# A change to a kernel

A Trainium2 kernel in raw Bass. Each change is traced through the code before it is run; then its result is given, and at the end why.

## The kernel

This version passes the check below. Parts that the changes do not touch are left out, as marked.

~~~python
from contextlib import ExitStack
import concourse.bass as bass
from concourse import mybir
F32 = mybir.dt.float32
F16 = mybir.dt.float16
I32 = mybir.dt.int32
ALU = mybir.AluOpType
ACT = mybir.ActivationFunctionType
X = mybir.AxisListType.X
P = 128
EPS = 1e-5
def decoder_layer(nc, x, ctx_768, W_qkv, b_qkv, W_out, b_out, Wq, Wkv, Wproj, bproj,
                  gate_w, ln_gamma, ln_beta, fc1s, b1s, fc2s, b2s, out):
    B, N, C = x.shape
    L, E = ctx_768.shape[1:]
    H = 16
    DH = C // H
    DK = Wq.shape[1] // H
    T = B * N
    ROWS = H * N
    TILES = ROWS // P
    KP = 125
    KC = L // KP
# ... lines 24 to 29 stand in the diff
    TT = T // CAP
    REP = P // NE
    ROUNDS = 7
    SCALE = float(DK) ** -0.5
    ATT = float(C) ** -0.5
    HALF = T // 2
    ctx = ExitStack()
    with ctx:
        def sb(name, shape, dt=F32):
            return ctx.enter_context(nc.sbuf_tensor(name, shape, dt))
        def sem(name):
# ... lines 41 to 48 stand in the diff
        headmask = sb("headmask", [P, H])
        tri = sb("tri", [CAP, CAP], F16)
        ones16 = sb("ones16", [CAP, CAP], F16)
        onesrow = sb("onesrow", [1, CAP])
        block = sb("block", [P, P], F16)
# ... lines 54 to 70 left out
        def at_first(name, shape, dt=F32):
            return first_space.enter_context(nc.sbuf_tensor(name, shape, dt))
# ... lines 73 to 85 left out
        oT = oT_space.enter_context(nc.sbuf_tensor("oT", [E, B, ROWS], F32))
        early_space = ExitStack()
        def early(name, shape, dt=F32):
            return early_space.enter_context(nc.sbuf_tensor(name, shape, dt))
# ... lines 90 to 95 left out
        xT = early("xT", [C, N])
# ... lines 97 to 104 left out
        arec = early("arec", [P, TILES])
        aT = early("aT", [N, ROWS])
        ao = early("ao", [N, C])
        aoT = early("aoT", [C, N])
        x1Thi = early("x1Thi", [C, N], F16)
# ... lines 110 to 130 stand in the diff
        fc2T = sb("fc2T", [P, NE * FC, C])
        G = sb("G", [CAP, TT, NE, CAP], F16)
        th = sb("th", [P, T])
        vals = sb("vals", [P, T])
        mge = sb("mge", [P, T], F16)
# ... lines 136 to 176 left out
        ld_x, ld_wq, ld_wkv, ld_qkv, ld_bias, ld_wproj, ld_small, ld_ffn, ld_late = (sem("ld_" + n) for n in (
            "x", "wq", "wkv", "qkv", "bias", "wproj", "small", "ffn", "late"))
        ld_ctx = [sem("ld_ctx0"), sem("ld_ctx1")]
        stored = sem("stored")
        passed = sem("passed")
        const_ready = sem("const_ready")
        wT_full = sem("wT_full")
        wT_ready = sem("wT_ready")
        mu_full = sem("mu_full")
        mu_ready = sem("mu_ready")
        mlo_ready = sem("mlo_ready")
        misc_full = [sem("misc_full0"), sem("misc_full1")]
        stats_done, aggr_done, eps_done, rstd_done, norm_done = ([sem(n + str(k)) for k in range(2)] for n in (
            "stats_done", "aggr_done", "eps_done", "rstd_done", "norm_done"))
        xT_ready, qkv_ready, amax_ready, es_ready, ep_ready, asum_ready, arec_ready, en_ready = (sem(n) for n in (
            "xT_ready", "qkv_ready", "amax_ready", "es_ready", "ep_ready", "asum_ready", "arec_ready", "en_ready"))
        aT_ready, ao_ready, aoT_ready, x1_ready = (sem(n) for n in ("aT_ready", "ao_ready", "aoT_ready", "x1_ready"))
        qT_ready, qblk_ready, arec_scaled, x1Thi_ready, x1Tlo_ready = (sem(n) for n in (
# ... lines 195 to 204 stand in the diff
        def wait(eng, s, val):
# ... lines 206 to 212 stand in the diff
                "c0": (cTlo_ready, 3, 1), "c1": (cTlo_ready, 3, 2), "c2": (cTlo_ready, 3, 3),
                "q0": (qlo_ready, 2, 1), "q1": (qlo_ready, 2, 2)}
        def stage(name):
            k = int(name in USES[1])
            return (k, USES[k].index(name)) if name in USES[k] else (None, None)
        def wait_full(eng, p, h, name):
            k, n = stage(name)
            eng.wait_ge(misc_full[k], count(p, h, len(USES[k]), n + 1))
        def wait_bank_read(eng, p, h, name):
            k, n = stage(name)
            s, per, off = READ[USES[k][n - 1]]
# ... lines 224 to 234 stand in the diff
        LD_LATE = 5 * 16
        LD_FFN = 2 * 16
        AGGR3 = 4 + 2 * TT
# ... lines 238 to 271 left out
        def _(sp):
            sp.dma_start(xin[:, :, :], x.rearrange("b n c -> n b c")).then_inc(ld_x, 16)
            sp.dma_start(wq[:, :], Wq).then_inc(ld_wq, 16)
            sp.dma_start(wkv[:, :], Wkv).then_inc(ld_wkv, 16)
            sp.dma_start(wqkv[:, :], W_qkv).then_inc(ld_qkv, 16)
            sp.dma_start(cf[0][:, :, :], ctx_768[0].rearrange("(p c) e -> p c e", p=KP)).then_inc(ld_ctx[0], 16)
            sp.dma_start(cf[1][:, :, :], ctx_768[1].rearrange("(p c) e -> p c e", p=KP)).then_inc(ld_ctx[1], 16)
            sp.dma_start(wproj[:, :, :], Wproj.rearrange("(a p) c -> p a c", p=P)).then_inc(ld_wproj, 16)
            sp.wait_ge(mu_ready, 8)
            sp.dma_start(fc1[:, :, :], fc1s.rearrange("e (f p) c -> p (e f) c", p=P)).then_inc(ld_ffn, 16)
            sp.dma_start(fc2[:, :, :], fc2s.rearrange("e c f -> c e f")).then_inc(ld_ffn, 16)
            def load_context(s, b):
                sp.dma_start(cf[s][:, :, :], ctx_768[b].rearrange("(p c) e -> p c e", p=KP)).then_inc(ld_ctx[s], 16)
            with sp.Fori(1, B // 2) as p:
                for h in range(2):
# ... lines 287 to 293 stand in the diff
            sp.dma_start(bet[:, :], ln_beta.partition_broadcast(CAP)).then_inc(ld_late, 16)
            sp.dma_start(b2r[:, :, :], b2s.unsqueeze(0)).then_inc(ld_late, 16)
            o = out.rearrange("b n c -> (b n) c").rearrange("(j t) c -> t j c", t=CAP)
            for g in range(2):
                sp.wait_ge(f_dve, OUT_READY[g])
                sp.dma_start(o[:, 4 * g:4 * g + 4, :], res[:, 4 * g:4 * g + 4, :]).then_inc(stored, 16)
            sp.wait_ge(stored, 32)
        @blk.gpsimd
        def _(pool):
# ... lines 303 to 340 left out
            def rstd(p, h, k):
                pool.wait_ge(aggr_done[k], count(p, h, 1, 1))
                pass_wait(pool)
                pool.tensor_scalar(ve[k][:, :], mv[k][:, 1:2], EPS, None, ALU.add).then_inc(eps_done[k], 1)
                pool.wait_ge(eps_done[k], count(p, h, 1, 1))
                pool.tensor_tensor(rs[k][:, :], ve[k][:, :], neghalf[0:N, 0:1], ALU.pow).then_inc(rstd_done[k], 1)
            def bc(ap, shape, axis):
                return ap.unsqueeze(axis).to_broadcast(shape)
            def mask_q(p, h):
                pool.wait_ge(qT_ready, count(p, h, 1, 1))
                pool.tensor_tensor(qblk[:, :, :], bc(qT[:, :], [C, H, N], 1), bc(headmask[:, :], [C, H, N], 2),
                                   ALU.mult).then_inc(qblk_ready, 1)
            def soften(p, h):
                pool.wait_ge(arec_scaled, count(p, h, 1, 1))
                pool.tensor_tensor(en[:, :, :], ep[:, :, :], bc(arec[:, :], [P, TILES, N], 2),
# ... lines 356 to 389 stand in the diff
                half(p, 0)
                half(p, 1)
            half(B // 2 - 1, 0, last=True)
            def f_rstd(n, after):
                pool.wait_ge(f_dve, after)
                pool.tensor_scalar(fve[:, :], fmv[:, :, 1], EPS, None, ALU.add).then_inc(f_pool, 1)
# ... lines 396 to 404 left out
            pool.tensor_tensor(y1[:, :, :], y1[:, :, :], bet[:, :].unsqueeze(1).to_broadcast([CAP, TT, C]),
                               ALU.add).then_inc(f_pool, 1)
# ... lines 407 to 409 left out
            pool.tensor_tensor(ylo[:, :, :], y1[:, :, :], yhi[:, :, :], ALU.subtract).then_inc(f_pool, 1)
        @blk.tensor
        def _(pe):
            def prep(name, p, h):
# ... lines 414 to 431 left out
                elif name in ("PT0", "PT1"):
                    pe.wait_ge(en_ready, count(p, h, 1, 1))
                    pass_wait(pe)
                    first = 0 if name == "PT0" else 4
# ... lines 436 to 461 left out
                else:
                    pe.wait_ge(x1Tlo_ready, count(p, h, 1, 1))
                    first = 0 if name == "q0" else H // 2
                    for k in range(H // 2):
                        o = m[0:E, k * N:(k + 1) * N]
                        pe.matmul(o, Mhi[:, first + k, :], x1Thi[:, :], start=True, stop=False)
# ... lines 468 to 547 stand in the diff
                        c = (4 * g + a) * P
                        ins = pe.transpose(bank[g][:, a * P:(a + 1) * P], wq[:, c:c + P], ident[:, :])
                    else:
# ... lines 551 to 561 left out
            def make_u(g):
                if g == 0:
                    pe.wait_ge(wT_ready, 6)
                    pe.wait_ge(ld_wproj, 16)
                if g >= 2:
                    pe.wait_ge(mu_ready, g - 1)
                    pe.wait_ge(mlo_ready, g - 1)
                for k in range(4):
                    a, q = 4 * (g // 2) + k, g % 2
                    ins = pe.matmul(bank[U_BANK[g]][0:E, k * P:(k + 1) * P], wvT[q * DK:(q + 1) * DK, a, :],
                                    wproj[q * DK:(q + 1) * DK, a, :], start=True, stop=True)
                ins.then_inc(mu_full, 1)
# ... lines 574 to 593 left out
            prep("PV", 0, 0)
            prep("c0", 0, 0)
            make_u(1)
            prep("aoT", 0, 0)
# ... lines 598 to 635 stand in the diff
                                    oT[:, g * B // 2:(g + 1) * B // 2, k * N:(k + 1) * N],
                                    start=(k == 0), stop=(k == H - 1))
                done(ins)
# ... lines 639 to 662 left out
            def turn_weights(g):
                if g >= 2:
                    pe.wait_ge(f_act, WT0 + g - 1)
                for a in range(4):
                    if g < NE:
                        src = fc1[:, 4 * g + a, :]
                    else:
                        src = fc2[:, g - NE, a * P:(a + 1) * P]
# ... lines 671 to 763 left out
        def _(act):
# ... lines 765 to 774 left out
            def copy(o, i):
                return act.activation(o, i, ACT.Copy)
            def turn_weight(g):
# ... lines 778 to 781 left out
                else:
                    w = wkT if g < 4 else wvT
                    copy(w[:, 4 * (g % 2):4 * (g % 2) + 4, :], b[:, :, 0:E]).then_inc(wT_ready, 1)
# ... lines 785 to 790 left out
            def make_u(g):
                act.wait_ge(mu_full, g + 5)
                copy(U[:, heads(g), :], bank[U_BANK[g]][0:E, :].rearrange("p (a k) -> p a k", k=P)).then_inc(mu_ready, 1)
            def prep(name, p, h):
                if name == "exp":
                    act.wait_ge(es_ready, count(p, h, 1, 1))
                    act.activation(ep[:, :, :], es[:, :, :], ACT.Exp).then_inc(ep_ready, 1)
                    return
                m = MISC[stage(name)[0]]
                wait_full(act, p, h, name)
                if name == "xT":
                    copy(xT[:, :], m[:, 0:N]).then_inc(xT_ready, 1)
                elif name == "x1T":
# ... lines 804 to 810 stand in the diff
                    copy(aT[:, 4 * P:ROWS], m[0:N, 0:ROWS - 4 * P]).then_inc(aT_ready, 1)
                elif name == "PV":
                    copy(ao[:, :], m[0:N, 0:C]).then_inc(ao_ready, 1)
                elif name == "aoT":
# ... lines 815 to 857 stand in the diff
            for g in range(2, 6):
                turn_weight(g)
            make_m(0)
            prep("exp", 0, 0)
# ... lines 862 to 865 left out
            prep("PT1", 0, 0)
            make_u(0)
            prep("PV", 0, 0)
            prep("c0", 0, 0)
# ... lines 870 to 898 stand in the diff
                act.wait_ge(f_pe, 6 + g)
                done(copy(xfT[:, g * HALF:(g + 1) * HALF], bank[4 + g][:, 0:HALF]))
            for g in range(2):
# ... lines 902 to 921 left out
        def _(dve):
            def bc(ap, shape, axis):
                return ap.unsqueeze(axis).to_broadcast(shape)
# ... lines 925 to 936 left out
            def prep(name, p, h):
                b = batch(p, h)
                k, _ = stage(name)
                if k is not None:
                    m = MISC[k]
                    wait_full(dve, p, h, name)
                if name == "stats1":
                    stats(xin[:, b, :], p, h, 0)
                elif name == "norm1":
                    norm(xin[:, b, :], p, h, 0)
                elif name == "qkv":
                    dve.tensor_scalar(qT[:, :], m[:, 0:N], bq[:, 0:1], None, ALU.add).then_inc(qT_ready, 1)
                    dve.tensor_scalar(kT[:, :], m[:, N:2 * N], bk[:, 0:1], None, ALU.add)
                    dve.tensor_tensor(v[:, :], m[0:N, P:2 * P], bv[:, :], ALU.add).then_inc(qkv_ready, 1)
                elif name == "S":
                    s = m[:, 0:TILES * N].rearrange("p (t n) -> p t n", n=N)
                    dve.tensor_reduce(amax[:, :], s, X, ALU.max, negate=True).then_inc(amax_ready, 1)
                    dve.wait_ge(amax_ready, count(p, h, 1, 1))
                    dve.tensor_tensor(es[:, :, :], s, bc(amax[:, :], [P, TILES, N], 2), ALU.add).then_inc(es_ready, 1)
                elif name == "soft":
                    dve.wait_ge(ep_ready, count(p, h, 1, 1))
                    dve.tensor_reduce(asum[:, :], ep[:, :, :], X, ALU.add).then_inc(asum_ready, 1)
                    dve.wait_ge(asum_ready, count(p, h, 1, 1))
                    dve.reciprocal(arec[:, :], asum[:, :]).then_inc(arec_ready, 1)
                    dve.wait_ge(arec_ready, count(p, h, 1, 1))
                    dve.tensor_scalar(arec[:, :], arec[:, :], ATT, None, ALU.mult).then_inc(arec_scaled, 1)
                elif name == "y":
                    dve.tensor_tensor(x1[:, b, :], m[0:N, 0:C], xin[:, b, :], ALU.add).then_inc(x1_ready, 1)
                    dve.wait_ge(x1_ready, count(p, h, 1, 1))
                    stats(x1[:, b, :], p, h, 1)
                elif name == "norm2":
                    norm(x1[:, b, :], p, h, 1)
                elif name in ("q0", "q1"):
# ... lines 970 to 1048 stand in the diff
            prep("norm1", 0, 0)
            dve.wait_ge(ld_bias, 48)
            def make_m(g):
                dve.wait_ge(mu_ready, g + 1)
                heads = slice(8 * (g // 2) + g % 2, 8 * (g // 2) + 8, 2)
                dve.scalar_tensor_tensor(Mlo[:, heads, :],
                                         bank[M_BANK[g]][:, :].rearrange("p (a k) -> p a k", k=P)[:, :, 0:E],
                                         SCALE, Mhi[:, heads, :], ALU.mult, ALU.subtract).then_inc(mlo_ready, 1)
# ... lines 1057 to 1061 left out
            make_m(1)
            make_m(2)
            prep("soft", 0, 0)
            make_m(3)
# ... lines 1066 to 1094 stand in the diff
                ins.then_inc(f_dve, 1)
                assert at is None or at == n[0], (at, n[0])
            def settle():
# ... lines 1098 to 1134 left out
            for r in range(ROUNDS):
# ... lines 1136 to 1139 left out
                done(dve.tensor_scalar(junk[:, :], vals[:, :], thr[:, 0:1], None, ALU.is_ge, ALU.add,
                                       accum_out=cnt[:, :]))
# ... lines 1142 to 1233 left out
~~~

## The check

Each version is built for the chip and then run in the instruction-level simulator with its race detector on. The run must end, and the outputs must be finite and agree with the reference within bounds. A version can fail by a data race, a semaphore race, a deadlock, NaN or inf, wrong values, a read of memory that it has not written, or a refusal by the build. The simulator fills memory that was never written with NaN and refuses most reads of bytes that still belong to an earlier tile. The race detector takes semaphore waits and drains, with what follows from them, as order. Queue order serves between TensorE's matmuls and transposes, except in the row-tile case below; on another engine it does not order a compute instruction's write after an earlier compute instruction's read, whatever the distance. It also counts as data races, when nothing orders them, two engines on one PSUM bank and 32-partition quadrant, reads included; two matmuls from different row tiles of one tiling mode into one bank and quadrant; and two Pool instructions in which different Q7 cores both read or both write the same 16 partitions, the cores being counted from each operand's start partition. A wait on an engine's compute instruction covers its earlier compute instructions. Most reads of SBUF or PSUM bytes last written under another tensor's name are refused, padding included.

## Change 1, to the kernel above

~~~diff
--- before.py
+++ after.py
@@ -24,6 +24,10 @@
     GROUPS = 3
     GB = KC // GROUPS
     GW = GB * KP
+    HALF_TILES = [4, 3]
+    HW = [P * n for n in HALF_TILES]
+    CHUNKS = 2 * KC
+    NMAX = TILES * GROUPS
     NE, F = fc1s.shape[:2]
     FC = F // P
     CAP = T // NE
@@ -41,8 +45,8 @@
             return ctx.enter_context(nc.semaphore(name))
         bank = [ctx.enter_context(nc.psum_tensor(f"bank{i}", [P, 512], F32)) for i in range(8)]
         SC = bank[0:3]
-        TP = bank[3:5]
-        ACC = bank[5]
+        MX = bank[3]
+        ACC = bank[4:6]
         MISC = bank[6:8]
         ident = sb("ident", [P, P])
         ident16 = sb("ident16", [P, P], F16)
@@ -110,21 +114,17 @@
         x1Tlo = early("x1Tlo", [C, N], F16)
         qT = early("qT", [C, N])
         cf = [early(f"cf{i}", [KP, KC, E]) for i in range(2)]
-        cs = [early(f"cs{i}", [KP, 2, KC, E], F16) for i in range(2)]
-        cT = [early(f"cT{i}", [E, 2, L], F16) for i in range(2)]
-        qhi = [early(f"qhi{i}", [E, ROWS], F16) for i in range(2)]
+        cs = [early(f"cs{i}", [KP, 2, KC, E + 1], F16) for i in range(2)]
+        cT = [early(f"cT{i}", [E + 1, 2, L], F16) for i in range(2)]
+        qhi = [early(f"qhi{i}", [E + 1, ROWS], F16) for i in range(2)]
         qlo = [early(f"qlo{i}", [E, ROWS], F16) for i in range(2)]
-        prob = [early(f"prob{i}", [P, L]) for i in range(2)]
-        pThi = [[early(f"pThi{k}_{i}", [KP, GB, P], F16) for i in range(2 if k < GROUPS - 1 else 1)]
-                for k in range(GROUPS)]
-        pTlo = [[early(f"pTlo{k}_{i}", [KP, GB, P], F16) for i in range(2 if k < GROUPS - 1 else 1)]
-                for k in range(GROUPS)]
-        mx3 = early("mx3", [P, GROUPS])
-        nmax = early("nmax", [P, 1])
-        sum3 = [early(f"sum3_{i}", [P, GROUPS]) for i in range(2)]
-        den = early("den", [P, 1])
-        rden = early("rden", [P, 1])
-        on = early("on", [P, E])
+        prob = [early(f"prob{i}", [KP, HW[0]]) for i in range(3)]
+        phi = [early(f"phi{i}", [KP, HW[0]], F16) for i in range(3)]
+        plo = [early(f"plo{i}", [KP, HW[0]], F16) for i in range(3)]
+        mx = early("mx", [P, TILES, GROUPS])
+        nmax = early("nmax", [P, TILES])
+        rden = early("rden", [P, HALF_TILES[0]])
+        on = [early(f"on{g}", [P, HALF_TILES[g], E]) for g in range(2)]
         early_space.close()
         oT_space.close()
         fc1T = sb("fc1T", [C, NE * FC, P])
@@ -195,10 +195,12 @@
             "qT_ready", "qblk_ready", "arec_scaled", "x1Thi_ready", "x1Tlo_ready"))
         qhi_ready, qlo_ready, cs_ready = (sem(n) for n in ("qhi_ready", "qlo_ready", "cs_ready"))
         cThi_ready, cTlo_ready = sem("cThi_ready"), sem("cTlo_ready")
-        sc_full, mx_done, nmax_ready, exp_done = (sem(n) for n in ("sc_full", "mx_done", "nmax_ready", "exp_done"))
-        tp_full, pThi_ready, pTlo_ready, pv_done = (sem(n) for n in ("tp_full", "pThi_ready", "pTlo_ready", "pv_done"))
-        den_ready, rden_ready, on_ready, oT_full, oT_ready = (sem(n) for n in (
-            "den_ready", "rden_ready", "on_ready", "oT_full", "oT_ready"))
+        ones_ready = sem("ones_ready")
+        mx_full, mx_done, nmax_ready, mxT_full, mxT_ready = (sem(n) for n in (
+            "mx_full", "mx_done", "nmax_ready", "mxT_full", "mxT_ready"))
+        sc_full, prob_ready, phi_ready, plo_ready, pv_done = (sem(n) for n in (
+            "sc_full", "prob_ready", "phi_ready", "plo_ready", "pv_done"))
+        rden_ready, on_ready, oT_full, oT_ready = (sem(n) for n in ("rden_ready", "on_ready", "oT_full", "oT_ready"))
         f_pe, f_dve, f_act, f_pool = (sem(n) for n in ("f_pe", "f_dve", "f_act", "f_pool"))
         def count(p, h, per, off):
             return p * (2 * per) + (h * per + off)
@@ -206,7 +208,7 @@
             if isinstance(val, int) and val <= 0:
                 return
             eng.wait_ge(s, val)
-        USES = [["xT", "qkv", "S", "PT0", "PT1", "c0", "c1"], ["PV", "aoT", "y", "x1T", "c2", "q0", "q1"]]
+        USES = [["xT", "qkv", "S", "PT0", "PT1", "c0", "c1", "c2"], ["PV", "aoT", "y", "x1T", "q0", "q1"]]
         READ = {"xT": (xT_ready, 1, 1), "qkv": (qkv_ready, 1, 1), "S": (es_ready, 1, 1),
                 "PT0": (aT_ready, 2, 1), "PT1": (aT_ready, 2, 2), "PV": (ao_ready, 1, 1),
                 "aoT": (aoT_ready, 1, 1), "y": (x1_ready, 1, 1), "x1T": (x1Tlo_ready, 1, 1),
@@ -224,11 +226,11 @@
             wait(eng, s, count(p, h, per, off if n >= 1 else off - per))
         def batch(p, h):
             return p * 2 + h
-        def tp_bank(h, t, k):
-            return TP[(3 * (h * TILES + t) + k) % 2]
-        def parts(h, t, k):
-            i = (h * TILES + t) % len(pThi[k])
-            return pThi[k][i], pTlo[k][i]
+        MAXIMA = [0] * 5 + [1, 1, 2, 1, 2, 1, 2, 1, 2, 1, 2, 1, 2, 1, 1] + [0] * 4
+        assert sum(MAXIMA) == NMAX and len(MAXIMA) == CHUNKS
+        def chunk(i):
+            g = i % 2
+            return i // 2, g, slice(g * HW[0], g * HW[0] + HW[g])
         M_BANK, U_BANK = [0, 1, 2, 3], [4, 5, 0, 1]
         CONSTS = 20
         LD_SMALL = 5 * 16
@@ -287,7 +289,7 @@
                     sp.wait_ge(cs_ready, count(p, h, 2, -2))
                     sp.wait_ge(cTlo_ready, count(p, h, GROUPS, -GROUPS))
                     load_context(h, p * 2 + h)
-            sp.wait_ge(oT_ready, B * TILES)
+            sp.wait_ge(oT_ready, 2 * B)
             for h in range(2):
                 sp.dma_start(x1p[h * N:(h + 1) * N, :, :], x1[:, h::2, :]).then_inc(ld_late, 16)
             sp.dma_start(gam[:, :], ln_gamma.partition_broadcast(CAP)).then_inc(ld_late, 16)
@@ -356,34 +358,37 @@
                                    ALU.mult).then_inc(en_ready, 1)
             def split_high(p, h):
                 pool.wait_ge(ld_ctx[h], (p + 1) * 16)
-                wait(pool, pv_done, count(p, h, TILES, -TILES))
+                wait(pool, pv_done, count(p, h, CHUNKS, -CHUNKS))
                 pass_wait(pool)
-                pool.tensor_copy(cs[h][:, 0, :, :], cf[h][:, :, :]).then_inc(cs_ready, 1)
+                pool.tensor_copy(cs[h][:, 0, :, 0:E], cf[h][:, :, :]).then_inc(cs_ready, 1)
             def split_low(p, h):
                 pool.wait_ge(cs_ready, count(p, h, 2, 1))
-                pool.tensor_tensor(cs[h][:, 1, :, :], cf[h][:, :, :], cs[h][:, 0, :, :],
+                pool.tensor_tensor(cs[h][:, 1, :, 0:E], cf[h][:, :, :], cs[h][:, 0, :, 0:E],
                                    ALU.subtract).then_inc(cs_ready, 1)
             def half(p, h, last=False):
                 np_, nh = (p, 1) if h == 0 else (p + 1, 0)
                 if not last:
                     rstd(p + 1, h, 0)
                 split_high(np_, nh)
-                rstd(np_, nh, 1)
+                split_low(np_, nh)
                 if not last:
                     mask_q(p + 1, h)
-                split_low(np_, nh)
-                if not last:
                     soften(p + 1, h)
+                    rstd(p + 1, h, 1)
             pool.wait_ge(const_ready, CONSTS)
             rstd(0, 0, 0)
             mask_q(0, 0)
             rstd(0, 1, 0)
+            for i in range(2):
+                pool.memset(cs[i][:, 0, :, E:E + 1], 1.0).then_inc(ones_ready, 1)
+                pool.memset(cT[i][E:E + 1, 0, :], 1.0).then_inc(ones_ready, 1)
             split_high(0, 0)
             soften(0, 0)
             split_low(0, 0)
             rstd(0, 0, 1)
             mask_q(0, 1)
             soften(0, 1)
+            rstd(0, 1, 1)
             half(0, 0)
             half(0, 1)
             with pool.Fori(1, B // 2 - 1) as p:
@@ -468,80 +473,87 @@
                         pe.matmul(o, Mhi[:, first + k, :], x1Tlo[:, :], start=False, stop=False)
                         ins = pe.matmul(o, Mlo[:, first + k, :], x1Thi[:, :], start=False, stop=True)
                 ins.then_inc(misc_full[stage(name)[0]], 1)
-            def scores(p, h, t, k):
-                if t == 0 and k == 0:
-                    pe.wait_ge(qlo_ready, count(p, h, 2, 2))
-                if t == 0:
-                    pe.wait_ge(cTlo_ready, count(p, h, GROUPS, k + 1))
-                wait(pe, exp_done, count(p, h, 3 * TILES, 3 * t + k - 2))
-                rows = slice(t * P, (t + 1) * P)
-                hi, lo = cT[h][:, 0, k * GW:(k + 1) * GW], cT[h][:, 1, k * GW:(k + 1) * GW]
-                o = SC[k][:, 0:GW]
-                pe.matmul(o, qhi[h][:, rows], hi, start=True, stop=False)
-                pe.matmul(o, qhi[h][:, rows], lo, start=False, stop=False)
-                pe.matmul(o, qlo[h][:, rows], hi, start=False, stop=True).then_inc(sc_full, 1)
-            def turn(p, h, t, k):
-                pe.wait_ge(exp_done, count(p, h, 3 * TILES, 3 * t + k + 1))
-                wait(pe, pTlo_ready, count(p, h, 3 * TILES, 3 * t + k - 1))
-                src = prob[(h * TILES + t) % 2]
-                for j in range(GB):
-                    c = (GB * k + j) * KP
-                    ins = pe.transpose(tp_bank(h, t, k)[0:KP, j * P:(j + 1) * P], src[:, c:c + KP], ident[:, :])
-                ins.then_inc(tp_full, 1)
-            def weigh(p, h, t, k):
-                s = h if t >= 0 else 1 - h
-                if t == 0 and k == 0:
+            def maximum(p, h, j):
+                t, k = j // GROUPS, j % GROUPS
+                if j == 0:
+                    pe.wait_ge(cTlo_ready, count(p, h, GROUPS, GROUPS))
+                    wait(pe, mxT_ready, count(p, h, 2, 0))
+                pe.wait_ge(qlo_ready, count(p, h, 2, 1 if (t + 1) * P <= HALF else 2))
+                wait(pe, mx_done, count(p, h, NMAX, j))
+                pe.matmul(MX[:, 0:GW], qhi[h][0:E, t * P:(t + 1) * P], cT[h][0:E, 0, k * GW:(k + 1) * GW],
+                          start=True, stop=True).then_inc(mx_full, 1)
+            def turn_maxima(p, h, g):
+                pe.wait_ge(nmax_ready, count(p, h, 1, 1))
+                wait(pe, mxT_ready, count(p, h, 2, g))
+                for a in range(HALF_TILES[g]):
+                    t = g * HALF_TILES[0] + a
+                    ins = pe.transpose(MX[0:1, a * P:(a + 1) * P], nmax[:, t:t + 1], ident[:, :])
+                ins.then_inc(mxT_full, 1)
+            def scores(p, h, i):
+                c, g, cols = chunk(i)
+                if i < 2:
+                    pe.wait_ge(mxT_ready, count(p, h, 2, g + 1))
+                wait(pe, phi_ready, count(p, h, CHUNKS, i - 2))
+                hi, lo = cT[h][:, 0, c * KP:(c + 1) * KP], cT[h][0:E, 1, c * KP:(c + 1) * KP]
+                o = SC[i % 3][0:KP, 0:HW[g]]
+                pe.matmul(o, hi, qhi[h][:, cols], start=True, stop=False)
+                pe.matmul(o, hi[0:E, :], qlo[h][:, cols], start=False, stop=False)
+                pe.matmul(o, lo, qhi[h][0:E, cols], start=False, stop=True).then_inc(sc_full, 1)
+            def weigh(p, h, i):
+                c, g, _ = chunk(i)
+                if i == 0:
                     pe.wait_ge(cs_ready, count(p, h, 2, 2))
-                if k == 0:
-                    wait(pe, oT_ready, count(p, h, TILES, t))
-                pe.wait_ge(pTlo_ready, count(p, h, 3 * TILES, 3 * t + k + 1))
-                o = ACC[:, 0:E]
-                pt = parts(h, t, k)
-                for j in range(GB):
-                    hi, lo = cs[s][:, 0, GB * k + j, :], cs[s][:, 1, GB * k + j, :]
-                    pe.matmul(o, pt[0][:, j, :], hi, start=(k == 0 and j == 0), stop=False)
-                    pe.matmul(o, pt[0][:, j, :], lo, start=False, stop=False)
-                    ins = pe.matmul(o, pt[1][:, j, :], hi, start=False, stop=(k == GROUPS - 1 and j == GB - 1))
-                if k == GROUPS - 1:
-                    ins.then_inc(pv_done, 1)
-            def turn_out(p, h, t):
-                pe.wait_ge(on_ready, count(p, h, TILES, t))
-                pe.transpose(ACC[0:E, P:2 * P], on[:, :], ident[:, :]).then_inc(oT_full, 1)
-            FIRST_STAGE = {(1, "c"): ["xT"], (2, "b"): ["qkv"], (3, "b"): ["S"], (5, "a"): ["PT0"], (5, "c"): ["PT1"],
-                           (6, "b"): ["PV", "c0"]}
-            SECOND_STAGE = {(0, "a"): ["aoT"], (0, "c"): ["c1", "y"], (2, "a"): ["x1T"], (2, "c"): ["c2"],
-                            (3, "c"): ["q0"], (4, "c"): ["q1"]}
-            def half(p, h, first=False, last=False, more_first=True):
+                if c == 0:
+                    wait(pe, oT_ready, count(p, h, 2, g - 1))
+                pe.wait_ge(plo_ready, count(p, h, CHUNKS, i + 1))
+                hi, lo = cs[h][:, 0, c, :], cs[h][:, 1, c, 0:E]
+                for a in range(HALF_TILES[g]):
+                    rows = slice(a * P, (a + 1) * P)
+                    o = ACC[g][:, a * P:a * P + E + 1]
+                    pe.matmul(o, phi[i % 3][:, rows], hi, start=(c == 0 and a == 0), stop=False, skip_group_check=True)
+                    pe.matmul(o[:, 0:E], phi[i % 3][:, rows], lo, start=False, stop=False, skip_group_check=True)
+                    ins = pe.matmul(o, plo[i % 3][:, rows], hi, start=False, stop=(c == KC - 1),
+                                    skip_group_check=True)
+                ins.then_inc(pv_done, 1)
+            def turn_out(p, h, g):
+                pe.wait_ge(on_ready, count(p, h, 2, g + 1))
+                g %= 2
+                for a in range(HALF_TILES[g]):
+                    ins = pe.transpose(ACC[g][0:E, a * P:(a + 1) * P], on[g][:, a, :], ident[:, :])
+                ins.then_inc(oT_full, 1)
+            FIRST_STAGE = {(5, "a"): ["xT"], (7, "a"): ["qkv"], (10, "a"): ["S"], (14, "a"): ["PT0"], (16, "a"): ["PT1"],
+                           (18, "a"): ["PV"], (20, "a"): ["aoT"], (22, "a"): ["y"], (22, "b"): ["c0"]}
+            SECOND_STAGE = {(0, "b"): ["c1"], (1, "a"): ["x1T"], (2, "a"): ["c2"], (3, "a"): ["q0"], (6, "a"): ["q1"]}
+            def half(p, h, last=False, more_first=True):
                 np_, nh = (p, 1) if h == 0 else (p + 1, 0)
-                def prepare(t, place):
-                    for name in FIRST_STAGE.get((t, place), []) if more_first else []:
+                j = 0
+                def prepare(i, place):
+                    for name in FIRST_STAGE.get((i, place), []) if more_first else []:
                         prep(name, p + 1, h)
-                    for name in SECOND_STAGE.get((t, place), []) if not last else []:
+                    for name in SECOND_STAGE.get((i, place), []) if not last else []:
                         prep(name, np_, nh)
-                for t in range(TILES):
-                    nxt = (p, h, t + 1) if t < TILES - 1 else (np_, nh, 0)
-                    before = not (first and t == 0)
-                    more = not (last and t == TILES - 1)
-                    if more:
-                        scores(*nxt, 0)
-                    if before:
-                        turn(p, h, t - 1, 2)
-                    if more:
-                        scores(*nxt, 1)
-                    turn(p, h, t, 0)
-                    if not (first and t < 2):
-                        turn_out(p, h, t - 1)
-                    prepare(t, "a")
-                    if more:
-                        scores(*nxt, 2)
-                    turn(p, h, t, 1)
-                    if before:
-                        weigh(p, h, t - 1, 0)
-                    prepare(t, "b")
-                    if before:
-                        weigh(p, h, t - 1, 1)
-                        weigh(p, h, t - 1, 2)
-                    prepare(t, "c")
+                for i in range(CHUNKS):
+                    if i + 2 < CHUNKS:
+                        scores(p, h, i + 2)
+                    elif not last:
+                        scores(np_, nh, i + 2 - CHUNKS)
+                    if i == 0 and not (isinstance(p, int) and p == 0 and h == 0):
+                        turn_out(p, h, -1)
+                    if i == CHUNKS - 1:
+                        turn_out(p, h, 0)
+                    prepare(i, "a")
+                    for m in range(0 if last else MAXIMA[i]):
+                        if m == 1:
+                            weigh(p, h, i)
+                        maximum(np_, nh, j)
+                        j += 1
+                    if last or MAXIMA[i] < 2:
+                        weigh(p, h, i)
+                    prepare(i, "b")
+                    if i == 20 and not last:
+                        turn_maxima(np_, nh, 0)
+                    if i == 21 and not last:
+                        turn_maxima(np_, nh, 1)
             def turn_weight(g):
                 for a in range(4):
                     if g < 2:
@@ -598,38 +610,41 @@
             prep("c1", 0, 0)
             pe.wait_ge(ld_small, LD_SMALL)
             prep("y", 0, 0)
+            prep("c2", 0, 0)
+            make_u(2)
             prep("xT", 0, 1)
-            make_u(2)
             prep("x1T", 0, 0)
             prep("qkv", 0, 1)
-            prep("c2", 0, 0)
             make_u(3)
-            prep("S", 0, 1)
             pe.wait_ge(mlo_ready, 4)
             prep("q0", 0, 0)
+            prep("S", 0, 1)
+            prep("q1", 0, 0)
             prep("PT0", 0, 1)
-            prep("q1", 0, 0)
             prep("PT1", 0, 1)
             prep("PV", 0, 1)
+            prep("aoT", 0, 1)
             prep("c0", 0, 1)
+            prep("y", 0, 1)
             pe.wait_ge(mu_ready, 8)
-            for k in range(GROUPS):
-                scores(0, 0, 0, k)
-            half(0, 0, first=True)
+            pe.wait_ge(ones_ready, 4)
+            for j in range(NMAX):
+                maximum(0, 0, j)
+            for g in range(2):
+                turn_maxima(0, 0, g)
+            scores(0, 0, 0)
+            scores(0, 0, 1)
+            half(0, 0)
             half(0, 1)
             with pe.Fori(1, B // 2 - 1) as p:
                 half(p, 0)
                 half(p, 1)
             half(B // 2 - 1, 0, more_first=False)
             half(B // 2 - 1, 1, last=True, more_first=False)
-            turn(B // 2, 0, -1, 2)
-            turn_out(B // 2, 0, -1)
-            for k in range(GROUPS):
-                weigh(B // 2, 0, -1, k)
-            turn_out(B // 2, 0, 0)
+            turn_out(B // 2 - 1, 1, 1)
             def done(ins):
                 ins.then_inc(f_pe, 1)
-            pe.wait_ge(oT_ready, B * TILES)
+            pe.wait_ge(oT_ready, 2 * B)
             for g in range(2):
                 for k in range(H):
                     ins = pe.matmul(bank[g][:, 0:HALF], U[:, k, :],
@@ -804,7 +819,7 @@
                     copy(x1Thi[:, :], m[:, 0:N]).then_inc(x1Thi_ready, 1)
                 elif name in ("c0", "c1", "c2"):
                     k = int(name[1])
-                    copy(cT[h][:, 0, k * GW:(k + 1) * GW], m[0:E, 0:GW]).then_inc(cThi_ready, 1)
+                    copy(cT[h][0:E, 0, k * GW:(k + 1) * GW], m[0:E, 0:GW]).then_inc(cThi_ready, 1)
                 elif name == "PT0":
                     copy(aT[:, 0:4 * P], m[0:N, :]).then_inc(aT_ready, 1)
                 elif name == "PT1":
@@ -815,43 +830,41 @@
                     copy(aoT[:, :], m[:, 0:N]).then_inc(aoT_ready, 1)
                 else:
                     c = HALF * (name == "q1")
-                    copy(qhi[h][:, c:c + HALF], m[0:E, 0:HALF]).then_inc(qhi_ready, 1)
-            def expo(p, h, t):
-                act.wait_ge(nmax_ready, count(p, h, TILES, t + 1))
-                i = (h * TILES + t) % 2
-                for k in range(GROUPS):
-                    act.activation(prob[i][:, k * GW:(k + 1) * GW], SC[k][:, 0:GW], ACT.Exp, bias=nmax[:, 0:1],
-                                   accum_out=sum3[i][:, k:k + 1]).then_inc(exp_done, 1)
-            def take(p, h, t, k):
-                act.wait_ge(tp_full, count(p, h, 3 * TILES, 3 * t + k + 1))
-                copy(parts(h, t, k)[0][:, :, :].rearrange("p j k -> p (j k)"), tp_bank(h, t, k)[0:KP, :]).then_inc(pThi_ready, 1)
-            def take_out(p, h, t, b):
-                act.wait_ge(oT_full, count(p, h, TILES, t))
-                copy(oT[:, b, ((t - 1) % TILES) * P:((t - 1) % TILES + 1) * P], ACC[0:E, P:2 * P]).then_inc(oT_ready, 1)
-            FIRST_STAGE = {(2, "a"): ["xT"], (3, "c"): ["exp"], (5, "b"): ["PT0"], (6, "a"): ["PT1"],
-                           (6, "c"): ["PV", "c0"]}
-            SECOND_STAGE = {(0, "b"): ["aoT"], (1, "a"): ["c1"], (2, "b"): ["x1T"], (3, "a"): ["c2"], (4, "a"): ["q0"],
-                            (5, "a"): ["q1"]}
-            def half(p, h, first=False, last=False, more_first=True):
+                    copy(qhi[h][0:E, c:c + HALF], m[0:E, 0:HALF]).then_inc(qhi_ready, 1)
+            def expo(p, h, i):
+                _, g, _ = chunk(i)
+                src = SC[i % 3][0:KP, 0:HW[g]]
+                act.wait_ge(sc_full, count(p, h, CHUNKS, i + 1))
+                wait(act, plo_ready, count(p, h, CHUNKS, i - 2))
+                act.activation(prob[i % 3][:, 0:HW[g]], src, ACT.Exp).then_inc(prob_ready, 1)
+                wait(act, pv_done, count(p, h, CHUNKS, i - 2))
+                act.activation(phi[i % 3][:, 0:HW[g]], src, ACT.Exp).then_inc(phi_ready, 1)
+            def take_maxima(p, h, g):
+                act.wait_ge(mxT_full, count(p, h, 2, g + 1))
+                copy(qhi[h][E:E + 1, g * HW[0]:g * HW[0] + HW[g]], MX[0:1, 0:HW[g]]).then_inc(mxT_ready, 1)
+            def take_out(p, h, g, b):
+                act.wait_ge(oT_full, count(p, h, 2, g + 1))
+                g %= 2
+                copy(oT[:, b, g * HW[0]:g * HW[0] + HW[g]], ACC[g][0:E, 0:HW[g]]).then_inc(oT_ready, 1)
+            FIRST_STAGE = {5: ["xT"], 11: ["exp"], 14: ["PT0"], 16: ["PT1"], 18: ["PV"], 20: ["aoT"], 22: ["c0"]}
+            SECOND_STAGE = {0: ["c1"], 1: ["x1T"], 2: ["c2"], 3: ["q0"], 6: ["q1"]}
+            def half(p, h, last=False, more_first=True):
                 np_, nh = (p, 1) if h == 0 else (p + 1, 0)
-                def prepare(t, place):
-                    for name in FIRST_STAGE.get((t, place), []) if more_first else []:
+                for i in range(CHUNKS):
+                    if i + 2 < CHUNKS:
+                        expo(p, h, i + 2)
+                    elif not last:
+                        expo(np_, nh, i + 2 - CHUNKS)
+                    if i == 0 and not (isinstance(p, int) and p == 0 and h == 0):
+                        take_out(p, h, -1, batch(p, h) - 1)
+                    if i == CHUNKS - 1:
+                        take_out(p, h, 0, batch(p, h))
+                    for name in FIRST_STAGE.get(i, []) if more_first else []:
                         prep(name, p + 1, h)
-                    for name in SECOND_STAGE.get((t, place), []) if not last else []:
+                    for name in SECOND_STAGE.get(i, []) if not last else []:
                         prep(name, np_, nh)
-                for t in range(TILES):
-                    nxt = (p, h, t + 1) if t < TILES - 1 else (np_, nh, 0)
-                    if not (first and t == 0):
-                        take(p, h, t - 1, 2)
-                    take(p, h, t, 0)
-                    if not (first and t < 2):
-                        take_out(p, h, t - 1, batch(p, h) - (t < 2))
-                    prepare(t, "a")
-                    take(p, h, t, 1)
-                    prepare(t, "b")
-                    if not (last and t == TILES - 1):
-                        expo(*nxt)
-                    prepare(t, "c")
+                    if i in (20, 21) and not last:
+                        take_maxima(np_, nh, i - 20)
             turn_weight(0)
             turn_weight(1)
             prep("xT", 0, 0)
@@ -870,29 +883,31 @@
             make_u(1)
             prep("aoT", 0, 0)
             prep("c1", 0, 0)
+            prep("c2", 0, 0)
+            make_u(2)
             prep("xT", 0, 1)
-            make_u(2)
             prep("x1T", 0, 0)
-            prep("c2", 0, 0)
             make_u(3)
+            prep("q0", 0, 0)
             prep("exp", 0, 1)
-            prep("q0", 0, 0)
+            prep("q1", 0, 0)
             prep("PT0", 0, 1)
-            prep("q1", 0, 0)
             prep("PT1", 0, 1)
             prep("PV", 0, 1)
+            prep("aoT", 0, 1)
             prep("c0", 0, 1)
+            take_maxima(0, 0, 0)
+            take_maxima(0, 0, 1)
             expo(0, 0, 0)
-            half(0, 0, first=True)
+            expo(0, 0, 1)
+            half(0, 0)
             half(0, 1)
             with act.Fori(1, B // 2 - 1) as p:
                 half(p, 0)
                 half(p, 1)
             half(B // 2 - 1, 0, more_first=False)
             half(B // 2 - 1, 1, last=True, more_first=False)
-            take(B // 2, 0, -1, 2)
-            take_out(B // 2, 0, -1, B - 1)
-            take_out(B // 2, 0, 0, B - 1)
+            take_out(B // 2 - 1, 1, 1, B - 1)
             def done(ins):
                 ins.then_inc(f_act, 1)
             for g in range(2):
@@ -970,79 +985,62 @@
                     k = int(name == "q1")
                     dve.wait_ge(qhi_ready, count(p, h, 2, k + 1))
                     cols = slice(k * HALF, (k + 1) * HALF)
-                    dve.tensor_tensor(qlo[h][:, cols], m[0:E, 0:HALF], qhi[h][:, cols],
+                    dve.tensor_tensor(qlo[h][:, cols], m[0:E, 0:HALF], qhi[h][0:E, cols],
                                       ALU.subtract).then_inc(qlo_ready, 1)
                 elif name in ("c0", "c1", "c2"):
                     k = int(name[1])
                     dve.wait_ge(cThi_ready, count(p, h, GROUPS, k + 1))
-                    dve.tensor_tensor(cT[h][:, 1, k * GW:(k + 1) * GW], m[0:E, 0:GW],
-                                      cT[h][:, 0, k * GW:(k + 1) * GW], ALU.subtract).then_inc(cTlo_ready, 1)
+                    dve.tensor_tensor(cT[h][0:E, 1, k * GW:(k + 1) * GW], m[0:E, 0:GW],
+                                      cT[h][0:E, 0, k * GW:(k + 1) * GW], ALU.subtract).then_inc(cTlo_ready, 1)
                 elif name == "x1T":
                     dve.wait_ge(x1Thi_ready, count(p, h, 1, 1))
                     dve.tensor_tensor(x1Tlo[:, :], m[:, 0:N], x1Thi[:, :], ALU.subtract).then_inc(x1Tlo_ready, 1)
-            def maximum(p, h, t, k):
-                dve.wait_ge(sc_full, count(p, h, 3 * TILES, 3 * t + k + 1))
-                if k == 0:
-                    wait(dve, nmax_ready, count(p, h, TILES, t))
-                dve.tensor_reduce(mx3[:, k:k + 1], SC[k][:, 0:GW], X, ALU.max).then_inc(mx_done, 1)
-            def maxima(p, h, t):
-                dve.wait_ge(mx_done, count(p, h, 3 * TILES, 3 * t + 3))
-                wait(dve, exp_done, count(p, h, 3 * TILES, 3 * t))
-                dve.tensor_reduce(nmax[:, :], mx3[:, :], X, ALU.max, negate=True).then_inc(nmax_ready, 1)
-            def take(p, h, t, k):
-                dve.wait_ge(pThi_ready, count(p, h, 3 * TILES, 3 * t + k + 1))
-                hi, lo = parts(h, t, k)
-                dve.tensor_tensor(lo[:, :, :].rearrange("p j k -> p (j k)"), tp_bank(h, t, k)[0:KP, :],
-                                  hi[:, :, :].rearrange("p j k -> p (j k)"),
-                                  ALU.subtract).then_inc(pTlo_ready, 1)
-            def denominators(p, h, t):
-                dve.wait_ge(exp_done, count(p, h, 3 * TILES, 3 * t))
-                wait(dve, rden_ready, count(p, h, TILES, t - 1))
-                dve.tensor_reduce(den[:, :], sum3[(h * TILES + t - 1) % 2][:, :], X, ALU.add).then_inc(den_ready, 1)
-            def invert(p, h, t):
-                dve.wait_ge(den_ready, count(p, h, TILES, t))
-                wait(dve, on_ready, count(p, h, TILES, t - 1))
-                dve.reciprocal(rden[:, :], den[:, :]).then_inc(rden_ready, 1)
-            def normalise(p, h, t):
-                dve.wait_ge(rden_ready, count(p, h, TILES, t))
-                dve.wait_ge(pv_done, count(p, h, TILES, t))
-                wait(dve, oT_full, count(p, h, TILES, t - 1))
-                dve.tensor_scalar(on[:, :], ACC[:, 0:E], rden[:, 0:1], None,
+            def maximum(p, h, j):
+                dve.wait_ge(mx_full, count(p, h, NMAX, j + 1))
+                if j == 0:
+                    wait(dve, nmax_ready, count(p, h, 1, 0))
+                dve.tensor_reduce(mx[:, j // GROUPS, j % GROUPS:j % GROUPS + 1], MX[:, 0:GW], X,
+                                  ALU.max).then_inc(mx_done, 1)
+            def maxima(p, h):
+                dve.wait_ge(mx_done, count(p, h, NMAX, NMAX))
+                wait(dve, mxT_full, count(p, h, 2, 0))
+                dve.tensor_reduce(nmax[:, :], mx[:, :, :], X, ALU.max, negate=True).then_inc(nmax_ready, 1)
+            def low_parts(p, h, i):
+                _, g, _ = chunk(i)
+                dve.wait_ge(phi_ready, count(p, h, CHUNKS, i + 1))
+                dve.tensor_tensor(plo[i % 3][:, 0:HW[g]], prob[i % 3][:, 0:HW[g]], phi[i % 3][:, 0:HW[g]],
+                                  ALU.subtract).then_inc(plo_ready, 1)
+            def normalise(p, h, g):
+                n = HALF_TILES[g]
+                o = ACC[g][:, :].rearrange("p (a k) -> p a k", k=P)
+                dve.wait_ge(pv_done, count(p, h, CHUNKS, CHUNKS - 1 + g))
+                wait(dve, on_ready, count(p, h, 2, g))
+                dve.reciprocal(rden[:, 0:n], o[:, 0:n, E]).then_inc(rden_ready, 1)
+                dve.wait_ge(rden_ready, count(p, h, 2, g + 1))
+                wait(dve, oT_full, count(p, h, 2, g - 1))
+                dve.tensor_tensor(on[g][:, :, :], o[:, 0:n, 0:E], bc(rden[:, 0:n], [P, n, E], 2),
                                   ALU.mult).then_inc(on_ready, 1)
-            FIRST_STAGE = {(0, "a"): ["stats1"], (0, "c"): ["norm1"], (2, "b"): ["qkv"], (3, "c"): ["S"], (4, "a"): ["soft"]}
-            SECOND_STAGE = {(0, "a"): ["c0"], (1, "a"): ["y", "c1"], (1, "c"): ["norm2"], (2, "b"): ["x1T"],
-                            (3, "a"): ["c2"], (4, "a"): ["q0"], (5, "a"): ["q1"]}
-            def half(p, h, first=False, last=False, more_first=True):
+            FIRST_STAGE = {1: ["stats1"], 3: ["norm1"], 7: ["qkv"], 10: ["S"], 12: ["soft"], 22: ["y"], 23: ["c0"]}
+            SECOND_STAGE = {0: ["norm2"], 1: ["c1"], 2: ["x1T"], 3: ["c2"], 4: ["q0"], 7: ["q1"]}
+            def half(p, h, last=False, more_first=True):
                 np_, nh = (p, 1) if h == 0 else (p + 1, 0)
-                def prepare(t, place):
-                    for name in FIRST_STAGE.get((t, place), []) if more_first else []:
+                j = 0
+                for i in range(CHUNKS):
+                    if i + 1 < CHUNKS:
+                        low_parts(p, h, i + 1)
+                    elif not last:
+                        low_parts(np_, nh, 0)
+                    if i >= CHUNKS - 2:
+                        normalise(p, h, i - CHUNKS + 2)
+                    for _ in range(0 if last else MAXIMA[i]):
+                        maximum(np_, nh, j)
+                        j += 1
+                    if j == NMAX and MAXIMA[i]:
+                        maxima(np_, nh)
+                    for name in FIRST_STAGE.get(i, []) if more_first else []:
                         prep(name, p + 1, h)
-                    for name in SECOND_STAGE.get((t, place), []) if not last else []:
+                    for name in SECOND_STAGE.get(i, []) if not last else []:
                         prep(name, np_, nh)
-                for t in range(TILES):
-                    nxt = (p, h, t + 1) if t < TILES - 1 else (np_, nh, 0)
-                    before = not (first and t == 0)
-                    more = not (last and t == TILES - 1)
-                    if more:
-                        maximum(*nxt, 0)
-                    if not (first and t < 2):
-                        normalise(p, h, t - 1)
-                    if before:
-                        denominators(p, h, t)
-                    if before:
-                        take(p, h, t - 1, 2)
-                    if more:
-                        maximum(*nxt, 1)
-                    if before:
-                        invert(p, h, t)
-                    if more:
-                        maximum(*nxt, 2)
-                        maxima(*nxt)
-                    prepare(t, "a")
-                    take(p, h, t, 0)
-                    prepare(t, "b")
-                    take(p, h, t, 1)
-                    prepare(t, "c")
             dve.wait_ge(const_ready, CONSTS)
             dve.wait_ge(ld_x, 16)
             prep("stats1", 0, 0)
@@ -1066,29 +1064,27 @@
             prep("c0", 0, 0)
             prep("c1", 0, 0)
             prep("y", 0, 0)
+            prep("c2", 0, 0)
             prep("norm2", 0, 0)
+            prep("x1T", 0, 0)
             prep("qkv", 0, 1)
-            prep("x1T", 0, 0)
-            prep("c2", 0, 0)
+            prep("q0", 0, 0)
             prep("S", 0, 1)
+            prep("q1", 0, 0)
             prep("soft", 0, 1)
-            prep("q0", 0, 0)
-            prep("q1", 0, 0)
-            for k in range(GROUPS):
-                maximum(0, 0, 0, k)
-            maxima(0, 0, 0)
-            half(0, 0, first=True)
+            prep("c0", 0, 1)
+            prep("y", 0, 1)
+            for j in range(NMAX):
+                maximum(0, 0, j)
+            maxima(0, 0)
+            low_parts(0, 0, 0)
+            half(0, 0)
             half(0, 1)
             with dve.Fori(1, B // 2 - 1) as p:
                 half(p, 0)
                 half(p, 1)
             half(B // 2 - 1, 0, more_first=False)
             half(B // 2 - 1, 1, last=True, more_first=False)
-            normalise(B // 2, 0, -1)
-            take(B // 2, 0, -1, 2)
-            denominators(B // 2, 0, 0)
-            invert(B // 2, 0, 0)
-            normalise(B // 2, 0, 0)
             n = [0]
             def done(ins, at=None):
                 n[0] += 1
~~~

### Trace

1. The hunks, in order.
- Constants: `HALF_TILES`, `HW` = [512, 384], `CHUNKS`, `NMAX`.
- PSUM: `MX` = bank 3, `ACC` = banks 4 and 5.
- SBUF: `cs` gains column E; `cT` and `qhi` gain partition E; three slots of `prob`, `phi`, `plo`; `mx`, `nmax`, `rden`, `on[g]`.
- New semaphores, `ones_ready` among them.
- `USES`: "c2" moves to `MISC[0]`.
- `MAXIMA`, `chunk`.
- SP waits for `oT_ready` 2B.
- Pool: splits write 0:E, `half` is reordered, four memsets are added.
- PE: `maximum`, `turn_maxima`, `scores`, `weigh`, `turn_out`, stage tables, prologue.
- ACT: `expo`, `take_maxima`, `take_out`, tables, prologue.
- DVE: `maximum`, `maxima`, `low_parts`, `normalise`, tables, prologue.

2. Sizes. `HALF_TILES` sums to TILES = 7, so ROWS = 896, N = 56, HALF = 448, B = 16. The old `take` copied a 512-column bank, so GB = 4, KC = 12, GW = 500, CHUNKS = 24, NMAX = 21. `MAXIMA` has 5 + 15 + 4 = 24 entries summing to 21, and the assert holds. The value of E is not printed. SBUF loses about 22 KB of `prob` and `pT` buffers and gains about 15 KB, so the total falls.

3. Pool memsets and their neighbours. The added lines, for i = 0, 1:
`pool.memset(cs[i][:, 0, :, E:E + 1], 1.0).then_inc(ones_ready, 1)`
`pool.memset(cT[i][E:E + 1, 0, :], 1.0).then_inc(ones_ready, 1)`
The first starts at partition 0 and covers 125 partitions, so partition E is written by core E // 16 (core 6 for E = 96, core 4 for E = 64). The second starts at partition E, so counted from the operand's start its writer is core 0. Do different cores write the same 16 partitions with no order? The Trainium skill, GPSIMD Engine Reference, states that consecutive Pool instructions are no barrier between cores and says to put a wait on the completion semaphore between them. No `pool.wait_ge(ones_ready, ...)` exists; the only wait on it is `pe.wait_ge(ones_ready, 4)`. The four memsets stand back to back. The next, `split_high(0, 0)`, waits on `ld_ctx[0]`, skips `pv_done` (-24), calls `pass_wait` (body left out), and writes `cs[0][:, 0, :, 0:E]` on partitions 0..124. Between the memsets themselves no line stands at all. For any E from 16 to 124 this meets the check's Pool rule: two cores writing one 16-partition group, unordered. This is a data race, independent of the schedule.

4. Who writes the extra row and column? `cs[i][:, 0, :, E]` and `cT[i][E, 0, :]` come from the memsets, ahead of `pe.wait_ge(ones_ready, 4)`. `cs[:, 1, :, E]` and `cT[E, 1, :]` are never written, but `lo` is sliced `0:E` in both `scores` and `weigh`. `qhi[h][E, :]` is filled by `take_maxima` for columns 0:512 and 512:896, and `scores` waits on `mxT_ready` g + 1 for i < 2. No unwritten byte is read.

5. Score ring. 24 is a multiple of 3, so slot i % 3 runs on across batches. For batch b, chunk i: `scores` waits `phi_ready` 24b + i - 2, the last ACT read of chunk i - 3 in that bank (i = 3 needs 1; batch 1, i = 0 needs 22, chunk 21, slot 0). `expo` waits `plo_ready` i - 2 before rewriting `prob` and `pv_done` i - 2 before `phi`. `low_parts` waits `phi_ready` i + 1, which covers the earlier `prob` write and, through ACT's `pv_done` wait, the PE read of the old `plo`. Each reuse has its wait.

6. Bank 3. `maximum` j waits `mx_done` 21b + j; j = 0 also waits `mxT_ready` 2b. `turn_maxima` waits `nmax_ready` b + 1, which follows `mx_done` 21(b + 1); g = 1 waits `mxT_ready` 2b + 1. DVE `maxima` waits `mxT_full` 2b before rewriting `nmax`. Tiles 0..2 end at column 384 and need q0 only; tile 3 (j = 9) asks `qlo_ready` offset 2. In the prologue `mlo_ready` 4 and `mu_ready` 8 free banks 0..5. One engine at a time holds the bank.

7. Banks 4 and 5. The Trainium skill, PSUM page, states that a first matmul clears the bits of the whole bank on the quadrants it writes and that later groups there, on disjoint columns and without a start of their own, overwrite. `start=(c == 0 and a == 0)` follows that: groups a = 1..3 sit at columns 128a..128a + E. `weigh` at c = 0 waits `oT_ready` 2b + g - 1, the copy of (b - 1, g). `normalise` waits `pv_done` 24b + 23 + g, `on_ready` 2b + g for `rden`, `oT_full` 2b + g - 1 for `on[g]`. `turn_out` waits `on_ready`; with g = -1 the count is 2b, group 1 of batch b - 1. The total of `oT_ready` is 32 = 2B, matching both final waits.

8. `MISC` order. In half b, bank 6 takes c1 and c2 of b + 1 (i = 0, 2), then xT, qkv, S, PT0, PT1, c0 of b + 2 (5, 7, 10, 14, 16, 22): the cycle of `USES[0]`. Bank 7 takes x1T, q0, q1 (1, 3, 6), then PV, aoT, y (18, 20, 22). The prologues follow the same cycles, and `cTlo_ready` counts c0, c1, c2 per batch in order. c0 of b + 2 rewrites `cT[h]` at i = 22, after the last `scores` of batch b at i = 21, ordered by `misc_full`.

9. Cycles of waits. PE's `maximum` at i = 5 needs c2 (DVE i = 3) and q0 (DVE i = 4); j = 9 falls at i = 11, after q1 (DVE i = 7). `maxima` runs at DVE i = 19, `turn_maxima` at PE 20 and 21, `take_maxima` at ACT 20 and 21, next `scores` at PE 22. `turn_out(0)` at PE 23 needs `normalise` at DVE 22, which needs `weigh` 22. Pool's `rstd(b + 2, 1)` follows y at DVE 22 and precedes norm2 at DVE 0 of the next half. `split_high(b + 1)` waits `pv_done` 24b. Every wait points backwards in this order.

10. Values. The subtracted maximum is rounded to fp16 and taken from high parts only, but it enters numerator and ones-column denominator alike and cancels; the exponentials stay near or below 1, within fp16.

11. Weighing. Steps 4 to 9 close on waits, most of them printed. Step 3 does not: the `cT` memset starting at partition E and the neighbouring `cs` memsets write the same partition group from different cores with no wait, in the prologue, on every schedule. A build refusal of an operand starting at partition E would come earlier, but E is not printed and the Trainium skill does not say that such a start is refused. The forecast is a data race at the Pool memsets.

Verdict before the run: it fails with a data race (chance of passing: 17 in 100).

### Result

The version failed with a data race.

~~~text
RaceCondition: Serialization hazard (Pool instruction with Q7 core 6 writing SBUF partitions 96-111 then Pool instruction with Q7 core 0 writing SBUF partitions 96-111): the earlier instruction is Pool instruction #31 and engine Pool is only synchronized with Pool instructions through #29 when the current instruction issues; two Q7 cores both reading, or both writing, the same 16 SBUF partitions at the same time can corrupt data and hang the Pool engine (seen on trn2 hardware). Make the Pool engine wait for the earlier instruction's completion before it issues the current one.
Earlier instruction:
I-146 :  PL Memset out=[dt.float16@cs0_set+96:[[2328, 125], [97, 12]]] mode=Const constant=15360  update:S[ones_ready]++1
Current instruction:
I-147 :  PL Memset out=[dt.float16@cT0_set+288000:[[3000, 1], [1, 1500]]] mode=Const constant=15360  update:S[ones_ready]++1
~~~

## Trying a fix

Step 3 found it. Instruction #31 is the `cs0` memset and the current one the `cT0` memset at E = 96; cores 6 and 0 share partitions 96-111. `cT0` to `cs1`, `cs1` to `cT1` and `cT1` to `split_high` repeat the slip. Each needs a completion wait.

~~~diff
--- before.py
+++ after.py
@@ -382,5 +382,7 @@
             for i in range(2):
                 pool.memset(cs[i][:, 0, :, E:E + 1], 1.0).then_inc(ones_ready, 1)
+                pool.wait_ge(ones_ready, 2 * i + 1)
                 pool.memset(cT[i][E:E + 1, 0, :], 1.0).then_inc(ones_ready, 1)
+                pool.wait_ge(ones_ready, 2 * i + 2)
             split_high(0, 0)
             soften(0, 0)
~~~

Waits for 1, 2, 3 and 4 put every memset's completion before the next Pool instruction, `split_high` included. Each later increment follows the wait before it, and the total stays 4 for PE, so neither a semaphore race nor a deadlock should arise. No space is added. The remaining risk is a second fault hidden by this early stop, likely in left-out lines or in the changed buffer addresses; passing is the likelier outcome. Chance of passing: 77 in 100.

The patched version passed the check.

The run confirms that completion waits between the memsets remove the race; the patched version was not run on a chip. It is a cure that keeps the memsets on Pool and gives up their overlap between cores. No wait was tested alone. The last pair, `cT1` to `split_high`, rests partly on the left-out body of `pass_wait`, so the need for the fourth wait is only likely.

## Why change 1 failed

The deciding rule comes from the check: two Q7 cores may not write one 16-partition group unordered, even in different tensors, and a core is counted from the operand's start partition. Before the change no memset wrote at partition E here: the printed `split_high` wrote `cs` from partition 0, which gives each group the same core every time. The message reports corruption and hangs seen on trn2, so harm on a chip is likely (not run).

The trace in hindsight. Step 3 decided it, before E was known. The result settles step 2's unprinted E as 96 and step 11's doubt: the build accepted operands starting at partition E. Step 3 mentions the left-out body of `pass_wait`, but that call does not stand between the memsets and the forecast does not rest on it. Step 8's ordering of c0 against the last `scores` rests on the printed `ins.then_inc(misc_full[stage(name)[0]], 1)` at the end of PE's `prep` and on ACT's `wait_full`; only the c0 branch itself is left out. The trace named no second fault, and the patched run showed none; the patched version keeps the waits that steps 5 to 9 rely on.

To carry over. When a change adds Pool instructions whose operands start at different partitions, count the Q7 cores of each operand from its start partition and check for an order by waits or explicit drains between any two instructions, adjacent or not, in which different cores both read or both write the same 16 partitions, even in different tensors.
